# A change to a kernel

A Trainium2 kernel in raw Bass. Each change is traced through the code before it is run; then its result is given, and at the end why.

## The inputs

From the reference program:

~~~python
kernel_name = 'mk_adj_ffn_d1_adj_r2_0c1cb7'
~~~

The reference program's inputs, by name, type and shape:

~~~text
x: float32 [8192, 128]
adj: float32 [8192, 8192]
L0_gnn_W: float32 [128, 128]
L0_ffn_W_fx: float32 [512, 128]
L0_ffn_b_fx: float32 [512]
L0_ffn_W_x: float32 [512, 128]
L0_ffn_b_x: float32 [512]
L0_ffn_W_slice: float32 [64, 64]
L0_ffn_b_slice: float32 [64]
L0_ffn_temperature: float32 [1, 8, 1, 1]
L0_ffn_hy_in_w: float32 [1168, 512]
L0_ffn_hy_conv_w: float32 [640, 3]
L0_ffn_hy_conv_b: float32 [640]
L0_ffn_hy_dt_bias: float32 [8]
L0_ffn_hy_A_log: float32 [8]
L0_ffn_hy_D: float32 [8]
L0_ffn_hy_fcD_w: float32 [8, 512]
L0_ffn_hy_norm_w: float32 [512]
L0_ffn_hy_out_w: float32 [512, 512]
L0_ffn_out_w: float32 [128, 512]
L0_ffn_out_b: float32 [128]
~~~

## The kernel

This version passes the check below. Parts that the changes do not touch are left out, as marked.

~~~python
from collections import namedtuple
from contextlib import ExitStack, contextmanager
import concourse.bass as bass
from concourse import mybir
ALU = mybir.AluOpType
ACT = mybir.ActivationFunctionType
AX = mybir.AxisListType
F32 = mybir.dt.float32
F32R = mybir.dt.float32r
P = 128
D = 128
CH = 512
T4 = CH // P
RING = 4
H = 8
HD = 64
G = 64
HG = H * G
INNER = H * HD
NS = 64
CONV = INNER + 2 * NS
KW = 3
PROJ = 2 * INNER + 2 * NS + 2 * H
LN_EPS = 1e-5
EXP_MAX = 88.0
DECAY_MIN = -1.0e4
Chunk = namedtuple("Chunk", "n m J first")
Seg = namedtuple("Seg", "rounds chunks")
class Steps:
    def __init__(self, sem, names):
        self.sem, self.names = sem, names.split()
    def value(self, name, rnd=0):
        return rnd * len(self.names) + self.names.index(name) + 1
def wait_step(eng, steps, name, rnd=0):
    eng.wait_ge(steps.sem, steps.value(name, rnd))
@contextmanager
def rounds(eng, count):
    if count == 1:
        yield 0
    else:
        with eng.Fori(0, count) as g:
            yield g
def plan_first_reading(blocks):
    plan, n, m = [], 0, 0
    for K in range(blocks):
        a, b = divmod(K, RING)
        sums, both = [], []
        straight = [Chunk(n + i, None, RING * a + b + 1 + i, False) for i in range(RING - 1 - b)]
        n += len(straight)
        if straight:
            sums.append(Seg(1, straight))
        loops = blocks // RING - 1 - a
        if loops:
            sums.append(Seg(loops, [Chunk(n + i, None, RING * (a + 1) + i, False) for i in range(RING)]))
            n += RING * loops
        done = 0
        for k in (1, a - 1) if a else ():
            if k:
                both.append(Seg(k, [Chunk(n + i, m + i, RING * done + i, done == 0 and i == 0) for i in range(RING)]))
                n, m, done = n + RING * k, m + RING * k, done + k
        both.append(Seg(1, [Chunk(n + i, m + i, RING * a + i, a == 0 and i == 0) for i in range(b + 1)]))
        n += b + 1
        m += b + 1
        plan.append((sums, both))
    return plan, n, m
def plan_second_reading(blocks, n, m):
    plan = []
    for I in reversed(range(blocks - 1)):
        a, b = divmod(I, RING)
        segs = []
        straight = RING - 1 - b
        if straight:
            segs.append(Seg(1, [Chunk(n + i, m + i, I + 1 + i, i == 0) for i in range(straight)]))
            n, m = n + straight, m + straight
        loops = blocks // RING - 1 - a
        parts = [loops] if straight else [1, loops - 1]
        if not I:
            parts = [loops - 1, 1]
        done = 0
        for k in parts:
            if k:
                segs.append(Seg(k, [Chunk(n + i, m + i, RING * (a + 1 + done) + i, not segs and i == 0)
                                    for i in range(RING)]))
                n, m, done = n + RING * k, m + RING * k, done + k
        plan.append((I, segs))
    return plan, n, m
def gnn_slice_ffn(nc, x, adj, gnn_W, W_fx, b_fx, W_x, b_x, W_slice, b_slice, temperature, in_w, conv_w,
                  conv_b, dt_bias, A_log, Dp, fcD_w, norm_w, hy_out_w, out_w, out_b, out):
    N = x.shape[0]
    BL = N // CH
    TILES = N // P
    first_plan, n1, m1 = plan_first_reading(BL)
    second_plan, n2, m2 = plan_second_reading(BL, n1, m1)
    assert n1 == BL * BL and n1 % RING == 0 and n2 % RING == 0 and m2 % 2 == 0
    SLICE_LAST = TILES + 4
    M0 = m1
    N0 = n1
    def sliced(m_base):
        i = m_base - M0
        k = i // 2
        return k if i > 0 and i % 2 == 1 and k <= TILES - 7 else None
    with ExitStack() as ctx:
        def sb(name, shape, dt=F32):
            return ctx.enter_context(nc.sbuf_tensor(name, shape, dt))
        def psum(name, shape):
            return ctx.enter_context(nc.psum_tensor(name, shape, F32))
        def sem(name):
            return ctx.enter_context(nc.semaphore(name))
# ... lines 109 to 112 left out
        bank_c = psum("bank_c", [P, CH])
# ... lines 114 to 120 left out
        s_lo = sb("s_lo", [P, 2, CH], F32R)
# ... lines 122 to 129 left out
        w_raw = sw
# ... lines 131 to 142 left out
        part = sb("part", [P, T4, BL])
# ... lines 144 to 169 left out
        sw_dram = nc.dram_tensor("sw_dram", [N, HG], F32, kind="Internal").ap()
        a_in = [sem(f"a_in{i}") for i in range(RING)]
        act_sum = sem("act_sum")
        dve_sum = sem("dve_sum")
        t_done = sem("t_done")
        hi_done = sem("hi_done")
        lo_done = sem("lo_done")
        sh_done = sem("sh_done")
        sl_done = sem("sl_done")
        mm_done = sem("mm_done")
# ... lines 180 to 185 left out
        w_landed = [sem(f"w_landed{i}") for i in range(2)]
# ... lines 187 to 212 left out
        units = [("in", in_w[r * P:min((r + 1) * P, PROJ), :], min(P, PROJ - r * P),
                  in_wT[:, :, r * P:min((r + 1) * P, PROJ)]) for r in range(-(-PROJ // P))]
        units += [("ho", hy_out_w[r * P:(r + 1) * P, :], P, hy_outT[:, :, r * P:(r + 1) * P])
                  for r in range(INNER // P)]
        units += [("fx", W_fx.rearrange("(t p) d -> p t d", p=P), P, W_fxT[:, :].rearrange("p (t d) -> p t d", t=T4))]
        units += [("ow", out_w[:, :], P, out_wT[:, :, :])]
        units += [("fd", fcD_w[:, :], H, fcD_T[:, :, :])]
        PER = 2
        unit_block = {u: u // PER for u in range(len(units))}
        c_uses = ["g", ("x", 0)]
        for K in range(BL):
            if K + 1 < BL:
                c_uses.append(("x", K + 1))
            c_uses += [("w", u) for u in unit_block if unit_block[u] == K]
        def c_use(u):
            return c_uses.index(u)
        w_sl = lnx[0:G, 0, 0:HD]
# ... lines 230 to 234 left out
        regions = [[ap, 0, size] for ap, size in (
            (supf, TILES * D), (logit[:, :, :].rearrange("p a g -> p (a g)"), 2 * HG),
            (expd[:, :, :].rearrange("p a g -> p (a g)"), 2 * HG))]
        def tmp(parts, *shape):
            size = 1
            for k in shape:
                size *= k
            region = next(r for r in regions if r[1] + size <= r[2])
            ap = region[0][0:parts, region[1]:region[1] + size]
            region[1] += size
            if len(shape) == 2:
                ap = ap.rearrange("p (a b) -> p a b", b=shape[1])
            return ap
        L = G
        KC = INNER // P
# ... lines 250 to 263 left out
        CK = KC + 2
# ... lines 265 to 307 left out
        MIX_V = Steps(sem("mix_v"), "snorm snorm_e rsnorm st_b st_s u uTc gpad C0 C1 xpad bpad c0 c1 c2 cb "
# ... lines 309 to 311 left out
        MIX_A = Steps(sem("mix_a"), "TT u_z cexp zexp dexp dln aexp dneg dec0 dec1 sqrt mhi")
        MIX_T = Steps(sem("mix_t"), "snorm st uT z xbc bc dt cb xtok seg0 seg1 fcd y ygT ot M")
        MIX_P = Steps(sem("mix_p"), "bdz")
# ... lines 315 to 320 left out
        def lin(base, step, g):
            return base + step * g
# ... lines 323 to 326 left out
        LAST_BLOCKS = [(r, n2 + r, m2 + r) for r in range(BL)]
        fin_m = [m1] + [segs[-1].chunks[-1].m + RING * (segs[-1].rounds - 1) + 1 for _, segs in second_plan]
        fin_xt = [sum(1 for m in range(m1, fm) if sliced(m) is not None) for fm in fin_m]
        def wide(vec, parts):
            return vec.partition_broadcast(parts)
        tiny = [
# ... lines 333 to 346 left out
        TINY_FIRST = 3
        TINY = 16 * (len(tiny) - TINY_FIRST)
        block = ctx.enter_context(nc.Block())
        @block.sync
        def _(sp):
            def load_x(i):
                b = i if i < BL else 2 * BL - 1 - i
                if 2 <= i < BL + 2:
                    wait_step(sp, prep_v, "norm", i - 2)
                if i >= BL + 2:
                    wait_step(sp, fin_v, "x1", i - BL - 2)
                sp.dma_start(x_in[:, i % 2], x_rows[b]).then_inc(x_landed[i % 2], 16)
            def load_w(u):
                kind, src, k, _ = units[u]
                if u >= 2:
                    sp.wait_ge(c_filled, c_use(("w", u - 2)) + 1)
                dst = w_raw[0:k, u % 2, :]
                if kind == "fx":
                    dst = dst.rearrange("p (t d) -> p t d", t=T4)
                sp.dma_start(dst, src).then_inc(w_landed[u % 2], 16)
            sp.dma_start(lnx[:, 1, :], gnn_W).then_inc(setup_in, 16)
            sp.dma_start(w_sl, W_slice).then_inc(setup_in, 16)
            sp.dma_start(w_x_c, W_x.rearrange("(h c) d -> c h d", c=HD)).then_inc(setup_in, 16)
            load_x(0)
            with nc.allow_non_contiguous_dma(reason="512 biases, turned"):
                for dst, src in tiny[:TINY_FIRST]:
                    sp.dma_start(dst, src).then_inc(logits_in, 16)
            def load(n, slot, K, J):
                sp.dma_start(a_ring[:, slot], a_rows[K][:, :, bass.ds(J * CH, CH)]).then_inc(a_in[slot], 16)
            for K, (sums, both) in enumerate(first_plan):
                if K + 1 < BL:
                    load_x(K + 1)
                for u in unit_block:
                    if unit_block[u] == K:
                        load_w(u)
                for seg in sums + both:
                    with rounds(sp, seg.rounds) as g:
                        for c in seg.chunks:
                            if seg in both and c.n - both[0].chunks[0].n >= RING:
                                sp.wait_ge(lo_done, lin(2 * (c.m - RING + 1), 2 * RING, g))
                            else:
                                if c.n >= RING - 1:
                                    sp.wait_ge(act_sum, lin(c.n - RING + 1, RING, g))
                                    sp.wait_ge(dve_sum, lin(c.n - RING + 1, RING, g))
                                if K and c.n - (sums + both)[0].chunks[0].n < RING:
                                    sp.wait_ge(t_done, 2 * both[0].chunks[0].m)
                            load(c.n, c.n % RING, K, lin(c.J, RING, g))
            load_x(BL)
            for I, segs in second_plan:
                load_x(2 * BL - 1 - I)
                for seg in segs:
                    with rounds(sp, seg.rounds) as g:
                        for c in seg.chunks:
                            if c.n < N0 + RING:
                                sp.wait_ge(act_sum, c.n - RING + 1)
                                sp.wait_ge(dve_sum, c.n - RING + 1)
                            sp.wait_ge(t_done, lin(2 * (c.m - RING + 1), 2 * RING, g))
                            load(c.n, c.n % RING, I, lin(c.J, RING, g))
            for i in range(2):
                sp.wait_ge(sw_out[i], 16 * (TILES // 2))
            def load_sw(r, n, m, g=0):
                sp.wait_ge(t_done, lin(2 * (m - RING + 1), 2 * RING, g))
                sp.dma_start(a_ring[:, n % RING], sw_rows[r + RING * g]).then_inc(a_in[n % RING], 16)
            def store_y(r, g=0):
                sp.wait_ge(y_done, lin(r + 1, RING, g))
                sp.dma_start(out_rows[g * -RING + (BL - 1 - r)], y_row[:, r % 2, :].rearrange("p (t d) -> p t d", t=T4))\
                    .then_inc(y_out[r % 2], 16)
# ... lines 414 to 421 left out
            for i in range(2):
                sp.wait_ge(y_out[i], 16 * (BL // 2))
        @block.tensor
        def _(pe):
            def turn(n, m, h, g=0):
                if h == 0:
                    pe.wait_ge(a_in[n % RING], lin(16 * (n // RING + 1), 16, g))
                if m >= 1:
                    pe.wait_ge(lo_done, lin(2 * (m - 1) + h + 1, 2 * RING, g))
                for s in range(2):
                    for t in range(T4):
                        at = s * CH + t * P
                        col = (2 * h + s) * P
                        ins = pe.transpose(turned[h][:, at:at + P], a_ring[:, n % RING, t, col:col + P], ident[:, :])
                ins.then_inc(t_done, 1)
            def contract(m, h, first, last, g=0, stat_hi=None, stat_lo=None, into=acc):
                pe.wait_ge(lo_done, lin(2 * m + h + 1, 2 * RING, g))
                slot = 2 * (m % 2) + h
                sh = s_hi[:, m % 2] if stat_hi is None else stat_hi
                sl = s_lo[:, m % 2] if stat_lo is None else stat_lo
                for s in range(2):
                    col = (2 * h + s) * P
                    mov_hi = hi[:, slot, s * CH:(s + 1) * CH]
                    mov_lo = lo[:, slot, s * CH:(s + 1) * CH]
                    opens = first and h == 0 and s == 0
                    closes = last and h == 1 and s == 1
                    pe.matmul(into[:, :], sh[:, col:col + P], mov_hi, start=opens, stop=False, skip_group_check=True)
                    pe.matmul(into[:, :], sh[:, col:col + P], mov_lo, start=False, stop=False, skip_group_check=True)
                    ins = pe.matmul(into[:, :], sl[:, col:col + P], mov_hi, start=False, stop=closes,
                                    skip_group_check=True)
                ins.then_inc(mm_done, 1)
            def chunk_sums(c, last, n_next, g=0):
                for h in range(2):
                    if n_next is not None:
                        turn(n_next, c.m + 1, h, g)
                    if h == 0:
                        pe.wait_ge(sl_done, lin(c.m + 1, RING, g))
                    contract(c.m, h, c.first, last, g)
            def weights_turned(use, src, k, cols):
                if use >= 1:
                    pe.wait_ge(c_copied, use)
                for t in range(T4):
                    ins = pe.transpose(bank_c[0:cols, t * P:t * P + k], src(t), ident[0:k, 0:k])
                ins.then_inc(c_filled, 1)
            def prepare(K):
                wait_step(pe, prep_v, "norm", K)
                weights_turned(c_use(("x", K)), lambda t: lnx[:, t, :], P, P)
                pe.wait_ge(c_copied, c_use(("x", K)) + 1)
                if K >= 2:
                    wait_step(pe, deg_v, "scaled", K - 2)
                bank = (bank_a, bank_b)[K % 2]
                for t in range(T4):
                    ins = pe.matmul(bank[:, t * D:(t + 1) * D], lnxT[:, t * P:(t + 1) * P], gnn_WT[:, :],
                                    start=True, stop=True)
                ins.then_inc(prep_t.sem, 1)
            pe.wait_ge(ident_ok, 4)
            pe.wait_ge(setup_in, 48)
            pe.transpose(bank_c[:, 0:P], lnx[:, 1, :], ident[:, :]).then_inc(c_filled, 1)
            pe.transpose(bank_a[0:HD, 0:G], w_sl, ident[0:G, 0:G]).then_inc(set_t.sem, 1)
            wait_step(pe, set_v, "wslT")
            for h in range(H):
                ins = pe.matmul(bank_a[:, h * G:(h + 1) * G], w_x_c[:, h, :], w_slT, start=True, stop=True)
            ins.then_inc(set_t.sem, 1)
            for h in range(H):
                ins = pe.matmul(bank_b[:, h * G:(h + 1) * G], b_x_wide[:, h, :], w_slT, start=True, stop=True)
            ins.then_inc(set_t.sem, 1)
            wait_step(pe, set_v, "blog")
            def prepare_weights(K):
                for u in unit_block:
                    if unit_block[u] == K:
                        k = units[u][2]
                        pe.wait_ge(w_landed[u % 2], 16 * (u // 2 + 1))
                        weights_turned(c_use(("w", u)), lambda t: w_raw[0:k, u % 2, t * P:(t + 1) * P], k, P)
            prepare(0)
            for h in range(2):
                turn(BL - 1, 0, h)
            prepare(1)
            prepare_weights(0)
            for K, (sums, both) in enumerate(first_plan):
                for i, seg in enumerate(both):
                    with rounds(pe, seg.rounds) as g:
                        for j, c in enumerate(seg.chunks):
                            last = i == len(both) - 1 and j == len(seg.chunks) - 1
                            if i == 0 and j == 0 and K >= 1:
                                pe.wait_ge(row_done, K)
                            n_next = c.n + 1
                            if last and K + 1 < BL:
                                n_next = first_plan[K + 1][1][0].chunks[0].n
                            chunk_sums(c, last, n_next, g)
                if K + 2 < BL:
                    prepare(K + 2)
                prepare_weights(K + 1)
            def finish(f):
                pe.wait_ge(fin_sums, f + 1)
                if f == 0:
                    wait_step(pe, deg_v, "scaled", BL - 1)
                else:
                    wait_step(pe, fin_v, "add", f - 1)
                    if fin_xt[f]:
                        pe.wait_ge(xtc_done, fin_xt[f])
                for t in range(T4):
                    ins = pe.transpose(bank_a[:, t * D:(t + 1) * D], row_st[:, t * P:(t + 1) * P], ident[:, :])
                ins.then_inc(fin_t.sem, 1)
            def slice_step(k, fins, g=0):
                R2 = RING // 2
                if 0 <= k < TILES:
                    pe.wait_ge(xa_done, lin(k + 1, R2, g))
                    wait_step(pe, fin_v, "add", fins - 1)
                    if k >= 1:
                        pe.wait_ge(xtc_done, lin(k, R2, g))
                    pe.transpose(bank_a[:, 0:P], xn_a[:, k % 2, :], ident[:, :]).then_inc(xt_done, 1)
                q = k - 1
                if 0 <= q < TILES:
                    if q >= 1:
                        pe.wait_ge(sm_done.sem, lin(sm_done.value("bias", q - 1), 3 * R2, g))
                    pe.wait_ge(xtc_done, lin(q + 1, R2, g))
                    pe.matmul(bank_c[:, :], xnT[:, q % 2, :], W_logT[:, :], start=True, stop=True).then_inc(lg_done, 1)
                q = k - 5
                if 0 <= q < TILES:
                    pe.wait_ge(sw_done.sem, lin(sw_done.value("weights", q), 2 * R2, g))
                    pe.wait_ge(xb_done, lin(q + 1, R2, g))
                    pe.matmul(bank_b[:, :], xn_b[:, q % 2, :], sw[:, q % 2, :], start=(q == 0), stop=(q == TILES - 1),
                              skip_group_check=True).then_inc(tt_done, 1)
# ... lines 545 to 565 left out
            def T_(name, rnd=0):
                return wait_step(pe, MIX_T, name)
            def inc(ins):
                ins.then_inc(MIX_T.sem, 1)
# ... lines 570 to 636 left out
            def back(r, g=0):
                pe.wait_ge(ot_done, lin(r + 1, RING, g))
                if r >= 1:
                    pe.wait_ge(y_done, lin(r, RING, g))
                for t in range(T4):
                    ins = pe.transpose(bank_a[:, t * D:(t + 1) * D], o_col[:, r % 2, t * P:(t + 1) * P], ident[:, :])
                ins.then_inc(nat_done, 1)
            def last_block(r, n, m, g=0, final=False, start=False):
                for h in range(2):
                    if not final:
                        turn(n + 1, m + 1, h, g)
                    if h == 0 and r >= 2:
                        pe.wait_ge(ot_done, lin(r - 1, RING, g))
                    contract(m, h, True, True, g, m_hi, m_lo, into=(acc, bank_c)[r % 2])
                if not start:
                    back(r - 1, g)
# ... lines 653 to 664 left out
        def _(act):
            def high(m, h, g=0):
                act.wait_ge(t_done, lin(2 * m + h + 1, 2 * RING, g))
                if m >= 2:
                    act.wait_ge(mm_done, lin(2 * (m - 2) + h + 1, 2 * RING, g))
                act.activation(hi[:, 2 * (m % 2) + h, :], turned[h][:, :], ACT.Copy).then_inc(hi_done, 1)
            def support_high(c, g=0):
                if c.m >= 2:
                    act.wait_ge(mm_done, lin(2 * (c.m - 1), 2 * RING, g))
                act.activation(s_hi[:, c.m % 2, :], supf[:, bass.ds(lin(c.J, RING, g) * CH, CH)], ACT.Copy)\
                    .then_inc(sh_done, 1)
            def row_sums(c, g=0):
                act.wait_ge(a_in[c.n % RING], lin(16 * (c.n // RING + 1), 16, g))
                if c.n >= 1:
                    act.wait_ge(act_sum, lin(c.n, RING, g))
                for t in range(2):
                    ins = act.activation(junk[:, t * CH:(t + 1) * CH], a_ring[:, c.n % RING, t, :], ACT.Copy,
                                         accum_out=part[:, t, bass.ds(lin(c.J, RING, g), 1)])
                ins.then_inc(act_sum, 1)
            def copy_c(use, dst, src):
                act.wait_ge(c_filled, use + 1)
                act.activation(dst, src, ACT.Copy).then_inc(c_copied, 1)
            def norm_root(K):
                wait_step(act, prep_v, "eps", K)
                act.activation(sd[:, :], mv[:, :, 1], ACT.Sqrt).then_inc(prep_a.sem, 1)
            def prepare(K):
                if K >= 1:
                    wait_step(act, prep_t, "support", K - 1)
                copy_c(c_use(("x", K)), lnxT[:, :], bank_c[:, :])
            def prepare_weights(K):
                for u in unit_block:
                    if unit_block[u] == K:
                        k, dst = units[u][2], units[u][3]
                        copy_c(c_use(("w", u)), dst,
                               bank_c[:, :].rearrange("p (t k) -> p t k", t=T4)[:, :, 0:k])
            def save_sums(K):
                act.wait_ge(mm_done, 2 * (first_plan[K][1][-1].chunks[-1].m + 1))
                act.activation(rows[:, BL - 1 - K, :], acc[:, :], ACT.Copy).then_inc(row_done, 1)
            copy_c(0, gnn_WT[:, :], bank_c[:, 0:P])
            norm_root(0)
            prepare(0)
            for K, (sums, both) in enumerate(first_plan):
                if K + 1 < BL:
                    norm_root(K + 1)
                for seg in sums:
                    with rounds(act, seg.rounds) as g:
                        for c in seg.chunks:
                            row_sums(c, g)
                for i, seg in enumerate(both):
                    with rounds(act, seg.rounds) as g:
                        for j, c in enumerate(seg.chunks):
                            row_sums(c, g)
                            if i == len(both) - 1 and j == len(seg.chunks) - 1:
                                wait_step(act, deg_v, "one", K)
                                act.activation(rsq[:, :], rsum[:, :], ACT.Sqrt).then_inc(deg_a.sem, 1)
                                high(c.m, 0, g)
                                wait_step(act, deg_v, "scaled", K)
                                support_high(c, g)
                                high(c.m, 1, g)
                            else:
                                support_high(c, g)
                                high(c.m, 0, g)
                                high(c.m, 1, g)
                            if i == 0 and j == 0:
                                if K >= 1:
                                    save_sums(K - 1)
                                if K + 1 < BL:
                                    prepare(K + 1)
                                prepare_weights(K)
            def slice_step(k, g=0):
                R2 = RING // 2
                if 0 <= k < TILES:
                    act.wait_ge(xt_done, lin(k + 1, R2, g))
                    if k >= 2:
                        act.wait_ge(lg_done, lin(k - 1, R2, g))
                    act.activation(xnT[:, k % 2, :], bank_a[:, 0:P], ACT.Copy).then_inc(xtc_done, 1)
                q = k - 2
                if 0 <= q < TILES:
                    act.wait_ge(sm_done.sem, lin(sm_done.value("shift", q), 3 * R2, g))
                    if q >= 2:
                        act.wait_ge(sw_done.sem, lin(sw_done.value("weights", q - 2), 2 * R2, g))
                    act.activation(expd[:, q % 2, :], logit[:, q % 2, :], ACT.Exp).then_inc(exp_done, 1)
# ... lines 747 to 762 left out
            def inc(ins):
                ins.then_inc(MIX_A.sem, 1)
# ... lines 765 to 787 left out
            def finish_columns(r, g=0):
                act.wait_ge(mm_done, lin(2 * (m2 + r + 1), 2 * RING, g))
                if r >= 2:
                    act.wait_ge(nat_done, lin(r - 1, RING, g))
                act.activation(o_col[:, r % 2, :], (acc, bank_c)[r % 2][:, :], ACT.Identity, bias=out_bc[:, 0:1])\
                    .then_inc(ot_done, 1)
            def last_block(r, n, m, g=0):
                high(m, 0, g)
                high(m, 1, g)
                if r >= 1:
                    finish_columns(r - 1, g)
# ... lines 799 to 805 left out
        def _(dve):
            def rest(m, h, g=0):
                dve.wait_ge(hi_done, lin(2 * m + h + 1, 2 * RING, g))
                slot = 2 * (m % 2) + h
                dve.tensor_tensor(lo[:, slot, :], turned[h][:, :], hi[:, slot, :], ALU.subtract).then_inc(lo_done, 1)
            def row_sums(c, g=0):
                dve.wait_ge(a_in[c.n % RING], lin(16 * (c.n // RING + 1), 16, g))
                dve.tensor_reduce(part[:, 2:T4, bass.ds(lin(c.J, RING, g), 1)],
                                  a_ring[:, c.n % RING, 2:T4, :], AX.X, ALU.add).then_inc(dve_sum, 1)
            def prepare(K):
                dve.wait_ge(x_landed[K % 2], 16 * (K // 2 + 1))
                for t in range(T4):
                    ins = dve.bn_stats(bn[:, t, :], x_in[:, K % 2, t, :])
                ins.then_inc(prep_v.sem, 1)
                wait_step(dve, prep_v, "stats", K)
                for t in range(T4):
                    ins = dve.bn_aggr(mv[:, t, :], bn[:, t, :])
                ins.then_inc(prep_v.sem, 1)
                wait_step(dve, prep_v, "aggr", K)
                dve.tensor_scalar(mv[:, :, 1], mv[:, :, 1], LN_EPS, None, ALU.add).then_inc(prep_v.sem, 1)
                wait_step(dve, prep_a, "sqrt", K)
                dve.reciprocal(rstd4[:, :], sd[:, :]).then_inc(prep_v.sem, 1)
                wait_step(dve, prep_v, "rstd", K)
                if K >= 1:
                    dve.wait_ge(c_filled, c_use(("x", K - 1)) + 1)
                else:
                    dve.wait_ge(c_filled, 1)
                    wait_step(dve, set_t, "wslT")
                for t in range(T4):
                    ins = dve.tensor_scalar(lnx[:, t, :], x_in[:, K % 2, t, :], mv[:, t, 0:1], rstd4[:, t:t + 1],
                                            ALU.subtract, ALU.mult)
                ins.then_inc(prep_v.sem, 1)
            def degrees(K):
                dve.wait_ge(act_sum, BL * (K + 1))
                dve.wait_ge(dve_sum, BL * (K + 1))
                dve.tensor_reduce(rsum[:, :], part[:, :, :], AX.X, ALU.add).then_inc(deg_v.sem, 1)
                wait_step(dve, deg_v, "rows", K)
                dve.tensor_scalar(rsum[:, :], rsum[:, :], 1.0, None, ALU.add).then_inc(deg_v.sem, 1)
                wait_step(dve, deg_a, "sqrt", K)
                dve.reciprocal(dcol[:, K * T4:(K + 1) * T4], rsq[:, :]).then_inc(deg_v.sem, 1)
                wait_step(dve, deg_v, "inv", K)
                wait_step(dve, prep_t, "support", K)
                bank = (bank_a, bank_b)[K % 2]
                dve.tensor_tensor(sup[:, K * T4:(K + 1) * T4, :], bank[:, :].rearrange("p (t d) -> p t d", t=T4),
                                  dcol[:, K * T4:(K + 1) * T4].unsqueeze(2).to_broadcast([P, T4, D]),
                                  ALU.mult).then_inc(deg_v.sem, 1)
            dve.wait_ge(logits_in, 16 * TINY_FIRST)
            dve.tensor_scalar(temp[:, :], temp[:, :], 1e-6, None, ALU.max).then_inc(set_v.sem, 1)
            wait_step(dve, set_v, "tmax")
            dve.reciprocal(rtemp[:, :], temp[:, :]).then_inc(set_v.sem, 1)
# ... lines 856 to 864 left out
            bl = b_log[:, :].rearrange("p (h g) -> p h g", h=H)
            dve.tensor_tensor(bl, bank_b[:, :].rearrange("p (h g) -> p h g", h=H),
                              bsl[:, :].unsqueeze(1).to_broadcast([P, H, G]), ALU.add).then_inc(set_v.sem, 1)
            wait_step(dve, set_v, "blog_sum")
            dve.tensor_tensor(bl, bl, rt, ALU.mult).then_inc(set_v.sem, 1)
            prepare(0)
            for K, (sums, both) in enumerate(first_plan):
                if K + 1 < BL:
                    prepare(K + 1)
                for seg in sums:
                    with rounds(dve, seg.rounds) as g:
                        for c in seg.chunks:
                            row_sums(c, g)
                for i, seg in enumerate(both):
                    with rounds(dve, seg.rounds) as g:
                        for j, c in enumerate(seg.chunks):
                            row_sums(c, g)
                            if i == len(both) - 1 and j == len(seg.chunks) - 1:
                                degrees(K)
                            rest(c.m, 0, g)
                            rest(c.m, 1, g)
            def finish(f):
                I = BL - 1 - f
                if f == 0:
                    dve.wait_ge(row_done, BL)
                    dve.tensor_copy(row_st[:, :], rows[:, f, :]).then_inc(fin_sums, 1)
                else:
                    dve.wait_ge(mm_done, 2 * fin_m[f])
                    dve.tensor_tensor(row_st[:, :], acc[:, :], rows[:, f, :], ALU.add).then_inc(fin_sums, 1)
                wait_step(dve, fin_t, "turned", f)
                dve.tensor_tensor(nat[:, :, :], bank_a[:, :].rearrange("p (t d) -> p t d", t=T4),
                                  sup[:, I * T4:(I + 1) * T4, :], ALU.add).then_inc(fin_v.sem, 1)
                wait_step(dve, fin_v, "add", f)
                dve.scalar_tensor_tensor(out=nat[:, :, :], in0=nat[:, :, :], scalar=0.0,
                                         in1=dcol[:, I * T4:(I + 1) * T4].unsqueeze(2).to_broadcast([P, T4, D]),
                                         op0=ALU.max, op1=ALU.mult).then_inc(fin_v.sem, 1)
                wait_step(dve, fin_v, "relu", f)
                i = BL + f
                dve.wait_ge(x_landed[i % 2], 16 * (i // 2 + 1))
                dve.tensor_tensor(x1[:, f * T4:(f + 1) * T4, :], nat[:, :, :], x_in[:, i % 2], ALU.add)\
                    .then_inc(fin_v.sem, 1)
            def slice_logits(k, g=0):
                R2 = RING // 2
                q = k - 1
                if 0 <= q < TILES:
                    lt = logit[:, q % 2, :].rearrange("p (h g) -> p h g", h=H)
                    dve.wait_ge(lg_done, lin(q + 1, R2, g))
                    if q >= 2:
                        dve.wait_ge(exp_done, lin(q - 1, R2, g))
                    dve.tensor_tensor(logit[:, q % 2, :], bank_c[:, :], b_log[:, :], ALU.add).then_inc(sm_done.sem, 1)
                    dve.wait_ge(sm_done.sem, lin(sm_done.value("bias", q), 3 * R2, g))
                    if q >= 1:
# ... lines 917 to 956 left out
                    def after(name):
                        dve.wait_ge(st_done.sem, lin(st_done.value(name, q), 7 * R2, g))
# ... lines 959 to 997 left out
            def V(name):
                wait_step(dve, MIX_V, name)
            def Aw(name):
                wait_step(dve, MIX_A, name)
            def Tw(name):
                wait_step(dve, MIX_T, name)
            order = iter(MIX_V.names)
            def inc(name, ins):
                assert next(order) == name, name
                ins.then_inc(MIX_V.sem, 1)
            def bc(ap, shape):
                return ap.unsqueeze(2).to_broadcast(shape)
# ... lines 1010 to 1123 left out
            def rows_out(r, g=0):
                dve.wait_ge(nat_done, lin(r + 1, RING, g))
                if r >= 2:
                    dve.wait_ge(y_out[r % 2], lin(16 * (r // 2), 16 * RING // 2, g))
                dve.tensor_tensor(y_row[:, r % 2, :].rearrange("p (t d) -> p t d", t=T4),
                                  bank_a[:, :].rearrange("p (t d) -> p t d", t=T4),
                                  x1[:, bass.ds(lin(r * T4, RING * T4, g), T4), :], ALU.add).then_inc(y_done, 1)
# ... lines 1131 to 1143 left out
        def _(pool):
            pool.memset(ident[:, :], 0.0).then_inc(ident_ok, 1)
            pool.memset(ones[:, :], 1.0)
            pool.memset(half[:, :], -0.5).then_inc(ident_ok, 1)
            pool.memset(sw_sum[:, :], 0.0)
            pool.memset(less[:, :], 1.0)
            pool.memset(more[:, :], 1.0)
            pool.memset(conv_ws[:, :, :], 0.0)
            pool.memset(conv_bs[:, :], 0.0).then_inc(ident_ok, 1)
            pool.wait_ge(ident_ok, 3)
            pool.affine_select(out=less[:, :], in_=less[:, :], compare_op=ALU.is_gt, fill=0.0, base=0,
                               pattern=[[1, L]], channel_multiplier=-1)
# ... lines 1156 to 1159 left out
            with nc.allow_non_contiguous_dma(reason="a few hundred parameters"):
                for dst, src in tiny[TINY_FIRST:]:
                    pool.dma_start(dst, src).then_inc(tiny_in, 16)
            def support_rest(c, g=0):
                pool.wait_ge(sh_done, lin(c.m + 1, RING, g))
                pool.tensor_tensor(s_lo[:, c.m % 2, :], supf[:, bass.ds(lin(c.J, RING, g) * CH, CH)],
                                   s_hi[:, c.m % 2, :], ALU.subtract).then_inc(sl_done, 1)
            def slice_step(k, g=0):
                R2 = RING // 2
                q = k - 3
                if 0 <= q < TILES:
                    s3 = sw[:, q % 2, :].rearrange("p (h g) -> p h g", h=H)
                    pool.wait_ge(rd_done.sem, lin(rd_done.value("inv", q), 2 * R2, g))
                    if q >= 2:
                        pool.wait_ge(tt_done, lin(q - 1, R2, g))
                        pool.wait_ge(sw_out[q % 2], lin(16 * (q // 2), 16, g))
                    pool.tensor_tensor(s3, expd[:, q % 2, :].rearrange("p (h g) -> p h g", h=H),
                                       rden[:, q % 2, :].unsqueeze(2).to_broadcast([P, H, G]), ALU.mult)\
                        .then_inc(sw_done.sem, 1)
                    pool.wait_ge(sw_done.sem, lin(sw_done.value("weights", q), 2 * R2, g))
                    pool.dma_start(sw_dram[bass.ds(lin(q * P, R2 * P, g), P), :], sw[:, q % 2, :])\
                        .then_inc(sw_out[q % 2], 16)
                    pool.tensor_tensor(sw_sum[:, :], sw_sum[:, :], sw[:, q % 2, :], ALU.add).then_inc(sw_done.sem, 1)
                q = k + 2
                if 0 <= q < TILES:
                    ti = lin(q, R2, g)
                    pool.wait_ge(st_done.sem, lin(st_done.value("var", q), 7 * R2, g))
                    pool.tensor_tensor(rstd[:, bass.ds(ti, 1)], vareps[:, q % 2:q % 2 + 1], half[:, :], ALU.pow)\
                        .then_inc(rstd_done, 1)
            for _, both in first_plan:
                for seg in both:
                    with rounds(pool, seg.rounds) as g:
                        for c in seg.chunks:
                            support_rest(c, g)
            for I, segs in second_plan:
                for seg in segs:
                    with rounds(pool, seg.rounds) as g:
                        for c in seg.chunks:
                            support_rest(c, g)
                            if c.m == M0:
# ... lines 1200 to 1204 left out
            for k in range(TILES - 6, SLICE_LAST + 1):
                slice_step(k)
            pool.wait_ge(fin_v.sem, fin_v.value("x1", BL - 1))
            pool.memset(bd, 0.0).then_inc(MIX_P.sem, 1)
INPUTS = ["x", "adj", "L0_gnn_W", "L0_ffn_W_fx", "L0_ffn_b_fx", "L0_ffn_W_x", "L0_ffn_b_x", "L0_ffn_W_slice",
          "L0_ffn_b_slice", "L0_ffn_temperature", "L0_ffn_hy_in_w", "L0_ffn_hy_conv_w", "L0_ffn_hy_conv_b",
          "L0_ffn_hy_dt_bias", "L0_ffn_hy_A_log", "L0_ffn_hy_D", "L0_ffn_hy_fcD_w", "L0_ffn_hy_norm_w",
          "L0_ffn_hy_out_w", "L0_ffn_out_w", "L0_ffn_out_b"]
def kernel(**inputs):
# ... lines 1214 to 1218 left out
    for name in INPUTS:
        a = np.ascontiguousarray(inputs[name])
        arrays[f"in_{name}"] = a
        args.append(nc.dram_tensor(f"in_{name}", a.shape, mybir.dt.from_np(a.dtype), kind="ExternalInput").ap())
    shape = tuple(inputs["x"].shape)
    out = nc.dram_tensor("out_x", shape, F32, kind="ExternalOutput").ap()
# ... lines 1225 to 1228 left out
~~~

## The check

Each version is built for the chip and then run in the instruction-level simulator with its race detector on. The run must end, and the outputs must be finite and agree with the reference within bounds. A version can fail by a data race, a semaphore race, a deadlock, NaN or inf, wrong values, a read of memory that it has not written, or a refusal by the build. The simulator fills memory that was never written with NaN and refuses most reads of bytes that still belong to an earlier tile. The race detector takes semaphore waits and drains, with what follows from them, as order. Queue order serves between TensorE's matmuls and transposes, except in the row-tile case below; on another engine it does not order a compute instruction's write after an earlier compute instruction's read, whatever the distance. It also counts as data races, when nothing orders them, two engines on one PSUM bank and 32-partition quadrant, reads included; two matmuls from different row tiles of one tiling mode into one bank and quadrant; and two Pool instructions in which different Q7 cores both read or both write the same 16 partitions, the cores being counted from each operand's start partition. A wait on an engine's compute instruction covers its earlier compute instructions. Most reads of SBUF or PSUM bytes last written under another tensor's name are refused, padding included.

## Change 1, to the kernel above

~~~diff
--- before.py
+++ after.py
@@ -24,7 +24,7 @@
 LN_EPS = 1e-5
 EXP_MAX = 88.0
 DECAY_MIN = -1.0e4
-Chunk = namedtuple("Chunk", "n m J first")
+Chunk = namedtuple("Chunk", "n m J k last")
 Seg = namedtuple("Seg", "rounds chunks")
 class Steps:
     def __init__(self, sem, names):
@@ -40,28 +40,37 @@
     else:
         with eng.Fori(0, count) as g:
             yield g
+def spread(a, b):
+    marks = [((i + 0.5) / len(a), 0, v) for i, v in enumerate(a)] + [((i + 0.5) / len(b), 1, v) for i, v in enumerate(b)]
+    return [v for _, _, v in sorted(marks)]
 def plan_first_reading(blocks):
     plan, n, m = [], 0, 0
+    groups = blocks // RING
     for K in range(blocks):
-        a, b = divmod(K, RING)
-        sums, both = [], []
-        straight = [Chunk(n + i, None, RING * a + b + 1 + i, False) for i in range(RING - 1 - b)]
-        n += len(straight)
-        if straight:
-            sums.append(Seg(1, straight))
-        loops = blocks // RING - 1 - a
-        if loops:
-            sums.append(Seg(loops, [Chunk(n + i, None, RING * (a + 1) + i, False) for i in range(RING)]))
-            n += RING * loops
-        done = 0
-        for k in (1, a - 1) if a else ():
-            if k:
-                both.append(Seg(k, [Chunk(n + i, m + i, RING * done + i, done == 0 and i == 0) for i in range(RING)]))
-                n, m, done = n + RING * k, m + RING * k, done + k
-        both.append(Seg(1, [Chunk(n + i, m + i, RING * a + i, a == 0 and i == 0) for i in range(b + 1)]))
-        n += b + 1
-        m += b + 1
-        plan.append((sums, both))
+        below, above = list(range(K)), list(range(K + 1, blocks))
+        if K < RING:
+            loop = above[RING:RING * (groups - 1)]
+            parts = [spread(above[:RING], below), loop, above[RING * (groups - 1):] + [K]]
+        elif K < RING * (groups - 1):
+            parts = [spread(above, below) + [K]]
+        else:
+            loop = below[RING:RING * (groups - 1)]
+            parts = [spread(above, below[:RING]), loop, below[RING * (groups - 1):] + [K]]
+        segs, k = [], 0
+        for part in parts:
+            looped = len(parts) > 1 and part is parts[1]
+            chunks = []
+            for J in part[:RING] if looped else part:
+                contracted = J <= K
+                chunks.append(Chunk(n, m if contracted else None, J, k if contracted and not looped else None, J == K))
+                n += 1
+                m += contracted
+                k += contracted
+            count = len(part) // RING if looped else 1
+            n += RING * (count - 1)
+            m += RING * (count - 1) * (chunks[0].m is not None)
+            segs.append(Seg(count, chunks))
+        plan.append(segs)
     return plan, n, m
 def plan_second_reading(blocks, n, m):
     plan = []
@@ -70,7 +79,7 @@
         segs = []
         straight = RING - 1 - b
         if straight:
-            segs.append(Seg(1, [Chunk(n + i, m + i, I + 1 + i, i == 0) for i in range(straight)]))
+            segs.append(Seg(1, [Chunk(n + i, m + i, I + 1 + i, i, False) for i in range(straight)]))
             n, m = n + straight, m + straight
         loops = blocks // RING - 1 - a
         parts = [loops] if straight else [1, loops - 1]
@@ -79,7 +88,7 @@
         done = 0
         for k in parts:
             if k:
-                segs.append(Seg(k, [Chunk(n + i, m + i, RING * (a + 1 + done) + i, not segs and i == 0)
+                segs.append(Seg(k, [Chunk(n + i, m + i, RING * (a + 1 + done) + i, i if not segs else None, False)
                                     for i in range(RING)]))
                 n, m, done = n + RING * k, m + RING * k, done + k
         plan.append((I, segs))
@@ -91,6 +100,13 @@
     TILES = N // P
     first_plan, n1, m1 = plan_first_reading(BL)
     second_plan, n2, m2 = plan_second_reading(BL, n1, m1)
+    contracted_at = {}
+    for segs in first_plan:
+        for seg in segs:
+            for r in range(seg.rounds):
+                contracted_at.update((c.n + RING * r, c.m + RING * r) for c in seg.chunks if c.m is not None)
+    n_at = {m: n for n, m in contracted_at.items()}
+    n_at[m1] = n1
     assert n1 == BL * BL and n1 % RING == 0 and n2 % RING == 0 and m2 % 2 == 0
     SLICE_LAST = TILES + 4
     M0 = m1
@@ -218,7 +234,8 @@
         units += [("ow", out_w[:, :], P, out_wT[:, :, :])]
         units += [("fd", fcD_w[:, :], H, fcD_T[:, :, :])]
         PER = 2
-        unit_block = {u: u // PER for u in range(len(units))}
+        FIRST_UNITS = RING
+        unit_block = {u: FIRST_UNITS + u // PER for u in range(len(units))}
         c_uses = ["g", ("x", 0)]
         for K in range(BL):
             if K + 1 < BL:
@@ -373,23 +390,27 @@
                     sp.dma_start(dst, src).then_inc(logits_in, 16)
             def load(n, slot, K, J):
                 sp.dma_start(a_ring[:, slot], a_rows[K][:, :, bass.ds(J * CH, CH)]).then_inc(a_in[slot], 16)
-            for K, (sums, both) in enumerate(first_plan):
+            for K, segs in enumerate(first_plan):
                 if K + 1 < BL:
                     load_x(K + 1)
                 for u in unit_block:
                     if unit_block[u] == K:
                         load_w(u)
-                for seg in sums + both:
+                for seg in segs:
                     with rounds(sp, seg.rounds) as g:
                         for c in seg.chunks:
-                            if seg in both and c.n - both[0].chunks[0].n >= RING:
-                                sp.wait_ge(lo_done, lin(2 * (c.m - RING + 1), 2 * RING, g))
-                            else:
-                                if c.n >= RING - 1:
-                                    sp.wait_ge(act_sum, lin(c.n - RING + 1, RING, g))
-                                    sp.wait_ge(dve_sum, lin(c.n - RING + 1, RING, g))
-                                if K and c.n - (sums + both)[0].chunks[0].n < RING:
-                                    sp.wait_ge(t_done, 2 * both[0].chunks[0].m)
+                            old = c.n - RING
+                            if old in contracted_at:
+                                sp.wait_ge(lo_done, 2 * (contracted_at[old] + 1))
+                            elif old >= 0:
+                                sp.wait_ge(act_sum, old + 1)
+                                sp.wait_ge(dve_sum, old + 1)
+                            if seg.rounds > 1:
+                                if c.m is not None:
+                                    sp.wait_ge(lo_done, lin(2 * (c.m - RING + 1), 2 * RING, g))
+                                else:
+                                    sp.wait_ge(act_sum, lin(old + 1, RING, g))
+                                    sp.wait_ge(dve_sum, lin(old + 1, RING, g))
                             load(c.n, c.n % RING, K, lin(c.J, RING, g))
             load_x(BL)
             for I, segs in second_plan:
@@ -456,16 +477,17 @@
                         turn(n_next, c.m + 1, h, g)
                     if h == 0:
                         pe.wait_ge(sl_done, lin(c.m + 1, RING, g))
-                    contract(c.m, h, c.first, last, g)
+                    contract(c.m, h, c.k == 0, last, g)
             def weights_turned(use, src, k, cols):
                 if use >= 1:
                     pe.wait_ge(c_copied, use)
                 for t in range(T4):
                     ins = pe.transpose(bank_c[0:cols, t * P:t * P + k], src(t), ident[0:k, 0:k])
                 ins.then_inc(c_filled, 1)
-            def prepare(K):
+            def turn_x(K):
                 wait_step(pe, prep_v, "norm", K)
                 weights_turned(c_use(("x", K)), lambda t: lnx[:, t, :], P, P)
+            def support(K):
                 pe.wait_ge(c_copied, c_use(("x", K)) + 1)
                 if K >= 2:
                     wait_step(pe, deg_v, "scaled", K - 2)
@@ -486,31 +508,33 @@
                 ins = pe.matmul(bank_b[:, h * G:(h + 1) * G], b_x_wide[:, h, :], w_slT, start=True, stop=True)
             ins.then_inc(set_t.sem, 1)
             wait_step(pe, set_v, "blog")
-            def prepare_weights(K):
-                for u in unit_block:
-                    if unit_block[u] == K:
-                        k = units[u][2]
-                        pe.wait_ge(w_landed[u % 2], 16 * (u // 2 + 1))
-                        weights_turned(c_use(("w", u)), lambda t: w_raw[0:k, u % 2, t * P:(t + 1) * P], k, P)
-            prepare(0)
+            def turn_weights(K, i):
+                u = PER * (K - FIRST_UNITS) + i
+                if 0 <= u and u in unit_block and unit_block[u] == K:
+                    k = units[u][2]
+                    pe.wait_ge(w_landed[u % 2], 16 * (u // 2 + 1))
+                    weights_turned(c_use(("w", u)), lambda t: w_raw[0:k, u % 2, t * P:(t + 1) * P], k, P)
+            turn_x(0)
+            support(0)
+            turn_x(1)
+            support(1)
             for h in range(2):
-                turn(BL - 1, 0, h)
-            prepare(1)
-            prepare_weights(0)
-            for K, (sums, both) in enumerate(first_plan):
-                for i, seg in enumerate(both):
+                turn(n_at[0], 0, h)
+            for K, segs in enumerate(first_plan):
+                for seg in segs:
                     with rounds(pe, seg.rounds) as g:
-                        for j, c in enumerate(seg.chunks):
-                            last = i == len(both) - 1 and j == len(seg.chunks) - 1
-                            if i == 0 and j == 0 and K >= 1:
+                        for c in seg.chunks:
+                            if c.m is None:
+                                continue
+                            if c.k == 0 and K >= 1:
                                 pe.wait_ge(row_done, K)
-                            n_next = c.n + 1
-                            if last and K + 1 < BL:
-                                n_next = first_plan[K + 1][1][0].chunks[0].n
-                            chunk_sums(c, last, n_next, g)
-                if K + 2 < BL:
-                    prepare(K + 2)
-                prepare_weights(K + 1)
+                            chunk_sums(c, c.last, n_at[c.m + 1], g)
+                            if c.k == 0 and 1 <= K < BL - 1:
+                                turn_x(K + 1)
+                            if c.k == 1 and K < BL - 1:
+                                support(K + 1)
+                            if c.k in (1, 2):
+                                turn_weights(K, c.k - 1)
             def finish(f):
                 pe.wait_ge(fin_sums, f + 1)
                 if f == 0:
@@ -687,34 +711,33 @@
             def norm_root(K):
                 wait_step(act, prep_v, "eps", K)
                 act.activation(sd[:, :], mv[:, :, 1], ACT.Sqrt).then_inc(prep_a.sem, 1)
-            def prepare(K):
+            def copy_x(K):
                 if K >= 1:
                     wait_step(act, prep_t, "support", K - 1)
                 copy_c(c_use(("x", K)), lnxT[:, :], bank_c[:, :])
-            def prepare_weights(K):
-                for u in unit_block:
-                    if unit_block[u] == K:
-                        k, dst = units[u][2], units[u][3]
-                        copy_c(c_use(("w", u)), dst,
-                               bank_c[:, :].rearrange("p (t k) -> p t k", t=T4)[:, :, 0:k])
+            def copy_weights(K, i):
+                u = PER * (K - FIRST_UNITS) + i
+                if 0 <= u and u in unit_block and unit_block[u] == K:
+                    k, dst = units[u][2], units[u][3]
+                    copy_c(c_use(("w", u)), dst, bank_c[:, :].rearrange("p (t k) -> p t k", t=T4)[:, :, 0:k])
             def save_sums(K):
-                act.wait_ge(mm_done, 2 * (first_plan[K][1][-1].chunks[-1].m + 1))
+                act.wait_ge(mm_done, 2 * (first_plan[K][-1].chunks[-1].m + 1))
                 act.activation(rows[:, BL - 1 - K, :], acc[:, :], ACT.Copy).then_inc(row_done, 1)
             copy_c(0, gnn_WT[:, :], bank_c[:, 0:P])
             norm_root(0)
-            prepare(0)
-            for K, (sums, both) in enumerate(first_plan):
+            copy_x(0)
+            for K, segs in enumerate(first_plan):
                 if K + 1 < BL:
                     norm_root(K + 1)
-                for seg in sums:
+                    if K == 0:
+                        copy_x(1)
+                for seg in segs:
                     with rounds(act, seg.rounds) as g:
                         for c in seg.chunks:
                             row_sums(c, g)
-                for i, seg in enumerate(both):
-                    with rounds(act, seg.rounds) as g:
-                        for j, c in enumerate(seg.chunks):
-                            row_sums(c, g)
-                            if i == len(both) - 1 and j == len(seg.chunks) - 1:
+                            if c.m is None:
+                                continue
+                            if c.last:
                                 wait_step(act, deg_v, "one", K)
                                 act.activation(rsq[:, :], rsum[:, :], ACT.Sqrt).then_inc(deg_a.sem, 1)
                                 high(c.m, 0, g)
@@ -725,12 +748,12 @@
                                 support_high(c, g)
                                 high(c.m, 0, g)
                                 high(c.m, 1, g)
-                            if i == 0 and j == 0:
-                                if K >= 1:
-                                    save_sums(K - 1)
-                                if K + 1 < BL:
-                                    prepare(K + 1)
-                                prepare_weights(K)
+                            if c.k == 0 and K >= 1:
+                                save_sums(K - 1)
+                            if c.k == 1 and K < BL - 1:
+                                copy_x(K + 1)
+                            if c.k in (2, 3):
+                                copy_weights(K, c.k - 2)
             def slice_step(k, g=0):
                 R2 = RING // 2
                 if 0 <= k < TILES:
@@ -868,21 +891,18 @@
             wait_step(dve, set_v, "blog_sum")
             dve.tensor_tensor(bl, bl, rt, ALU.mult).then_inc(set_v.sem, 1)
             prepare(0)
-            for K, (sums, both) in enumerate(first_plan):
+            for K, segs in enumerate(first_plan):
                 if K + 1 < BL:
                     prepare(K + 1)
-                for seg in sums:
+                for seg in segs:
                     with rounds(dve, seg.rounds) as g:
                         for c in seg.chunks:
                             row_sums(c, g)
-                for i, seg in enumerate(both):
-                    with rounds(dve, seg.rounds) as g:
-                        for j, c in enumerate(seg.chunks):
-                            row_sums(c, g)
-                            if i == len(both) - 1 and j == len(seg.chunks) - 1:
+                            if c.last:
                                 degrees(K)
-                            rest(c.m, 0, g)
-                            rest(c.m, 1, g)
+                            if c.m is not None:
+                                rest(c.m, 0, g)
+                                rest(c.m, 1, g)
             def finish(f):
                 I = BL - 1 - f
                 if f == 0:
@@ -1186,11 +1206,13 @@
                     pool.wait_ge(st_done.sem, lin(st_done.value("var", q), 7 * R2, g))
                     pool.tensor_tensor(rstd[:, bass.ds(ti, 1)], vareps[:, q % 2:q % 2 + 1], half[:, :], ALU.pow)\
                         .then_inc(rstd_done, 1)
-            for _, both in first_plan:
-                for seg in both:
-                    with rounds(pool, seg.rounds) as g:
-                        for c in seg.chunks:
-                            support_rest(c, g)
+            for segs in first_plan:
+                for seg in segs:
+                    if seg.chunks[-1].m is not None:
+                        with rounds(pool, seg.rounds) as g:
+                            for c in seg.chunks:
+                                if c.m is not None:
+                                    support_rest(c, g)
             for I, segs in second_plan:
                 for seg in segs:
                     with rounds(pool, seg.rounds) as g:
~~~

### Trace

1. Diff, in order:
 - `Chunk` gains `k`, `last` and loses `first`.
 - `spread` and a rewritten `plan_first_reading` give one mixed chunk order per block.
 - `plan_second_reading` fills the new fields.
 - `contracted_at` and `n_at` map n and m.
 - `unit_block` starts at block 4 (`w_raw`, `bank_c`, `c_filled`, `c_copied`).
 - SP: new ring waits (`a_ring`, `lo_done`, `act_sum`, `dve_sum`).
 - PE: `prepare` splits into `turn_x` and `support`; `turn_weights` is hung on `c.k`.
 - ACT: `copy_x`, `copy_weights`, `save_sums` are hung on `c.k`.
 - DVE: one loop with `row_sums`, `degrees`, `rest`.
 - Pool: `support_rest` gains a segment test (`s_lo`, `sl_done`).

2. Sizes. `PROJ` is 1168, so there are 10 + 4 + 1 + 1 + 1 = 17 units, and the last has `unit_block` 4 + 16 // 2 = 12. BL must exceed 12 and be a multiple of 4; BL = 16 is used below. For K < 4 the parts do not depend on BL, apart from the loop count and the tail.

3. Plan by hand. K=0: `above` is 1..15, part 0 is [1,2,3,4], the loop is 5..12 in two rounds, the tail is [13,14,15,0]. n runs 0..15, and the only contracted chunk is n=15, m=0, k=0, last. K=1: `spread([2,3,4,5],[0])` has marks .125, .375, .625, .875 against .5, giving [2,3,0,4,5]. So n=18 is J=0, m=1, k=0; the loop is n=21..28; the tail is J=14, 15, 1, with n=31 as m=2, k=1, last. K=2: the marks of [0,1] are .25 and .75, giving [3,0,4,5,1,6]. A middle block K=6 is one part ending in [6]. K=15: part 0 is [0,1,2,3], the loop is 4..11 contracted, the tail is 12..15. Total n = 256, so the assertion's `n1` terms hold.

4. Second plan: `k` is `i` in a first segment and otherwise None or i of the straight segment, so `c.k == 0` equals the old `first`.

5. SP ring. Does a contracted chunk's slot get overwritten early? `sp.wait_ge(lo_done, 2 * (contracted_at[old] + 1))` waits for `rest(m,1)`, which follows DVE's own row sum. It also waits on `hi_done`, which follows ACT's row sum and `t_done`. For n=22 (old=18, m=1) the value is 4. In the K=15 loop, `lin(2 * (c.m - RING + 1), 2 * RING, g)` names the same slot's previous round. An uncontracted old chunk has only the two row-sum readers, both waited for. Ordered.

6. Bank_c uses. `c_uses` is g, x0, x1, x2, …, and in block 4 it is x5, w0, w1. PE issues x(K+1) after k=0, then w at k=1 and k=2; ACT copies at k=1, 2, 3. The orders agree. Could the first blocks cycle? PE's `turn_x(1)` needs `norm` 1, which DVE gives in `prepare(1)` after `norm_root(1)`; `support(1)` needs `copy_x(1)`, which ACT issues before its row sums. No cycle. Block 4 has k up to 4, so `c.k in (2, 3)` is reached.

7. `save_sums(K-1)` sits after ACT's k=0 highs; PE's `pe.wait_ge(row_done, K)` precedes that chunk's contraction. For K=1 ACT needs `mm_done` 2, from m=0. This closes.

8. DVE: `degrees(K)` waits for `act_sum` 16(K+1), and `last` is the final n of the block. `part` is rewritten by ACT only after it has waited on `scaled` K. Closed.

9. Pool. The new test is `if seg.chunks[-1].m is not None:` around the whole segment. Is the last chunk contracted in every segment that has contracted chunks? K=1, part 0 is J = [2,3,0,4,5]; its last J=5 exceeds K, so its `m` is None. The segment is skipped although n=18 (m=1) must be processed. K=2 ends in 6 (mark .875 against .75), and K=3 likewise (.875 against .833). Skipped are m=1, then m=3,4, then m=6,7,8. K=4..11 end in [K]; K=12 ends in a `below` mark .875 against .833; those are kept.

10. What PE does with m=1. After m=0, `sl_done` is 1. PE runs `chunk_sums` for n=18. Its `turn(n_next, c.m + 1, h, g)` turns n=31 half 0, making `t_done` 5, and it then waits for `sl_done` 2 by `pe.wait_ge(sl_done, lin(c.m + 1, RING, g))`. Pool skipped m=1, so its next work is m=2, behind `sh_done` 3.

11. Can ACT reach m=2 while PE waits? SP loads n=19..31 need only `lo_done` 2 and 4 and row sums. `rest(1,h)` depends on `high(1,h)`, not on a contraction. At n=31 ACT does the root, then `high(2,0)` with `t_done` 5 and `mm_done` 1, both present. `degrees(1)` needs `support(1)`, already done. `support_high` for m=2 needs `mm_done` 2, present. So `sh_done` reaches 3.

12. Pool then runs `support_rest` for m=2, writes `s_lo[:, 0]` and raises `sl_done` to 2. PE is released for m=1 and issues `pe.matmul(into[:, :], sl[:, col:col + P], mov_hi, …)` with `sl = s_lo[:, 1]`. Only m=0 and m=2 have been written, both in slot 0. `support_rest` is the only printed writer of `s_lo`, and slot 1 has had no write. This is a read of never-written SBUF, reached by forced dependencies on every schedule.

13. Afterwards PE waits for `sl_done` 3 at m=2. Pool's next work is m=5, needing `sh_done` 6. ACT's `support_high` for m=4 waits for `mm_done` 6, which needs m=2 contracted. That is a cycle, so the run would also hang, but later than the bad read.

14. Left-out lines (second-reading loops, tail of `slice_logits`, the `kernel` body) cannot supply the missing Pool work, since Pool's loop is printed. Two faults rank: the matmul on unwritten `s_lo[:, 1]` comes first and is certain; the deadlock follows at m=2. If the simulator let the NaN operand through unreported, the hang would be what shows. The forecast is a failure by a read of memory that was never written.

Verdict before the run: it reads memory that it has not written, or goes out of bounds (chance of passing: 2 in 100).

### Result

The version read memory that it had not written, or went out of bounds.

~~~text
RuntimeError: Attempt to read data for sbuf tensor s_lo (id: 12) accessed memory that's uninitialized
~~~

## Trying a fix

Step 9 finds the fault: the last-chunk test skips K=1's mixed segment. The message's uninitialized `s_lo` is step 12's slot 1, read for m=1. Pool must enter every segment that holds a contracted chunk and still skip purely summed loops; only its guard needs mending.

~~~diff
--- before.py
+++ after.py
@@ -1209,5 +1209,5 @@
             for segs in first_plan:
                 for seg in segs:
-                    if seg.chunks[-1].m is not None:
+                    if any(c.m is not None for c in seg.chunks):
                         with rounds(pool, seg.rounds) as g:
                             for c in seg.chunks:
~~~

Pool now runs `support_rest` for every m in order, so `s_lo` slot 1 is written for m=1 and `sl_done` equals m + 1 before each contraction; the hang of step 13 goes too. Loops are wholly contracted or wholly summed, so the `RING` strides hold. The risk is a later fault never reached so far, in the weight units of blocks 4 to 12 or in the left-out second-reading loops; the printed waits show no cycle there. Chance of passing: 88 in 100.

The patched version passed the check.

The run confirms that the new guard clears the failure and that no second fault shows under the check; the patched version was not run on a chip. The patch cures the fault: Pool now does work it had left out. The try says that `sl_done` equals m + 1 before each contraction; it is at least m + 1, since `support_high` for m + 1 waits only for m - 1 to be contracted and Pool may therefore already have done m + 1, in the other slot. It adds no wait and gives up neither an overlap nor a part of the change. Purely summed segments are still skipped, and Pool's other loop, over `second_plan`, has no such test to mend.

## Why change 1 failed

The rule is that a counting semaphore stands for a number of operations, not for a particular `m`. It comes from `pe.wait_ge(sl_done, lin(c.m + 1, RING, g))`, which means the right `s_lo` slot only while Pool runs `support_rest` once for every m, in order. Before the change Pool looped over `both`, where every chunk was contracted, so no test was needed.

A chip would be harmed too (not run): by the code it would multiply whatever slot 1 held and then stall, as `sl_done` falls short.

The trace in hindsight. The forecast before the run was right, and by the real cause. Step 9 decided it, by taking the last element of each mixed segment against the new test; steps 10 to 12 carried it to the matmul.

The result settles step 14's doubt: the simulator reports the read. The hang of step 13 was never seen in a run. By the code ACT would already stop at `high(3, 1)`, which needs `t_done` 8, and that also hangs on m = 2 being contracted. The patched version lacks the hang, since no m is skipped there. BL = 16 was assumed, but the skipped m do not depend on it. No deciding step rested on left-out lines.

To carry over. When a plan starts to mix two kinds of work in one segment, check each engine's test on a single representative chunk, and check that the counting semaphore still stands for the same item on both sides.
